# A change to a kernel

A Trainium2 kernel in Tile for eight cores. Each change is traced through the code before it is run; then its result is given, and at the end why.

## The inputs

From the reference program:

~~~python
kernel_name = 'mk_xattn_ffn_d2_seqx_r8_af16db'
~~~

The reference program's inputs, by name, type and shape, before any split over the cores:

~~~text
x: bfloat16 [32, 128, 128]
ctx_1024: bfloat16 [32, 128, 128]
mask_BxS2_fk1: bfloat16 [32, 128]
L0_xattn_Wq: bfloat16 [128, 128]
L0_xattn_bq: bfloat16 [128]
L0_xattn_Wk: bfloat16 [128, 128]
L0_xattn_bk: bfloat16 [128]
L0_xattn_Wv: bfloat16 [128, 128]
L0_xattn_bv: bfloat16 [128]
L0_xattn_Wo: bfloat16 [128, 128]
L0_xattn_bo: bfloat16 [128]
L0_ffn_gate_w: bfloat16 [32, 128]
L0_ffn_w1: bfloat16 [32, 128, 96]
L0_ffn_w3: bfloat16 [32, 128, 96]
L0_ffn_w2: bfloat16 [32, 96, 128]
L0_ffn_e_bias: bfloat16 [32]
L1_xattn_Wq: bfloat16 [128, 1024]
L1_xattn_Wk: bfloat16 [128, 1024]
L1_xattn_Wv: bfloat16 [128, 1024]
L1_xattn_Wo: bfloat16 [1024, 128]
L1_ffn_gate_w: bfloat16 [128, 8]
L1_ffn_w1: bfloat16 [8, 128, 64]
L1_ffn_w3: bfloat16 [8, 128, 64]
L1_ffn_w2: bfloat16 [8, 64, 128]
L1_ffn_ws1: bfloat16 [128, 128]
L1_ffn_ws3: bfloat16 [128, 128]
L1_ffn_ws2: bfloat16 [128, 128]
~~~

## The kernel

This version passes the check below. Parts that the changes do not touch are left out, as marked.

~~~python
from contextlib import contextmanager
import concourse.bass as bass
import concourse.tile as tile
from concourse import mybir
from concourse.kernels.custom_comms.operand import DstId, remote_transfer
from concourse.libnrt import PhysicalAddress, get_dma_mask_from_physical, logical_to_physical_core_id
F32 = mybir.dt.float32
BF = mybir.dt.bfloat16
HF = mybir.dt.float16
I32 = mybir.dt.int32
ACTF = mybir.ActivationFunctionType
ALU = mybir.AluOpType
AX = mybir.AxisListType
NB = 4
S = 128
D = 128
T = NB * S
H = 16
def input_shard_spec():
    c = ("core_a", "core_b", "hbm")
    return {
        "x": (c, None, None),
        "ctx_1024": (c, None, None),
        "mask_BxS2_fk1": (c, None),
    }
def route_to_rank0(arm):
    rank = arm.logical % 8
    first = arm.logical - rank
    phys = [logical_to_physical_core_id(first + r, arm.node_id_4 & 1, trn_type="TRN2") for r in range(8)]
    masks = [get_dma_mask_from_physical(p, phys[0]) for p in phys]
    assert phys[rank] == arm.pa.phys, (phys, arm)
    return rank, PhysicalAddress.from_phys(phys[0]), masks[rank], sum(m.bit_count() for m in masks)
NUDGE = [
    273, 3, -1486, 1422, 3909, 424, 4580, -608, 974, -4098, -110, -19582, -1129, -161, -707, 6121, 758, 2406, 2108,
# ... lines 35 to 69 left out
    def __init__(self, rec, name, shape, dtype, cls=None, ready=0.0, ordered=False):
        self.rec, self.name, self.shape, self.dtype, self.cls = rec, name, list(shape), dtype, cls
        self.ready, self.ordered = ready, ordered
        self.tile = None
        self.slot = None
# ... lines 75 to 97 left out
    def resolve(self):
        return self[:].resolve()
class View:
    def __init__(self, v, chain, lo, hi, n, p):
        self.v, self.chain, self.lo, self.hi, self.n, self.p = v, chain, lo, hi, n, p
    def then(self, f):
        return View(self.v, self.chain + [f], self.lo, self.hi, self.n, self.p)
    def __getitem__(self, idx):
        return self.then(lambda t: t[idx])
    def rearrange(self, *a, **k):
        return self.then(lambda t: t.rearrange(*a, **k))
    def to_broadcast(self, shape):
        return self.then(lambda t: t.to_broadcast(shape))
    def resolve(self):
        t = self.v.tile
        for f in self.chain:
            t = f(t)
        return t
def bc(view, axis, n):
    def f(ap):
        a = ap.unsqueeze(axis)
        shape = list(a.shape)
        shape[axis] = n
        return a.to_broadcast(shape)
    return view.then(f)
class Op:
    def __init__(self, engine):
        self.engine, self.calls, self.reads, self.writes, self.cost, self.after = engine, [], [], [], 0.0, []
        self.cols = self.work = 0.0
        self.rows = (128, 128)
        self.boost = 0.0
        self.options = None
class Engine:
    def __init__(self, rec, key, real):
        self._rec, self._key, self._real = rec, key, real
    def __getattr__(self, method):
        def call(*a, **k):
            return self._rec.record(self._key, getattr(self._real, method), method, a, k)
        return call
LAT = {("PE", "PE"): 0, ("PE", "ACT"): 210, ("PE", "DVE"): 210, ("PE", "POOL"): 210,
       ("ACT", "ACT"): 150, ("DVE", "DVE"): 125, ("POOL", "POOL"): 110}
PE_FAST, PE_LONG, PE_SLOW = 0.417, 0.513, 0.834
PE_TICK, PE_BUSY = 3413.0, 3350.0
BOOST = 1000.0
WARM = 12
EXP, SILU = ACTF.Exp, ACTF.Silu
PLAN = [(EXP, [("attn0", 0), ("attn0", 1)]), (SILU, [("ffn0", 0), ("ffn0", 1)]),
        (EXP, [("attn1", 0), ("attn1", 1)]), (SILU, [("ffn1", 0), ("ffn1", 1)])]
HOLD = False
GROUP = 2
VIA = (1, 4, 7, 10)
LEAN = {"DVE": 0.0}
def gap(a, engine, data):
    if a.engine == engine and not data:
        return 0
    return LAT.get((a.engine, engine), 130)
class Recorder:
    def __init__(self, tc, slots):
        nc = tc.nc
        self.tc, self.ops, self.blk, self.slots = tc, [], None, slots
        self.eng = {k: Engine(self, k, r) for k, r in
                    (("DVE", nc.vector), ("ACT", nc.scalar), ("POOL", nc.gpsimd), ("PE", nc.tensor))}
        self.boost = 0.0
        self.filler = None
# ... lines 162 to 196 left out
    def record(self, key, fn, method, a, k):
        out = k.get("out", a[0] if a else None)
        ins_ = [x for x in list(a) + list(k.values()) if isinstance(x, View) and x is not out]
        op = self.blk if self.blk is not None else Op(key)
        op.boost = self.boost
        assert op.engine == key
        op.calls.append((fn, a, k))
        if key == "PE":
            rhs = k.get("rhs")
            n, p = (rhs.n, rhs.p) if rhs is not None else (128, 128)
            op.cols += max(55, n if p == 128 else 0.62 * n if p in (32, 64) else n)
            op.work += n * p / 128
# ... lines 209 to 213 left out
        op.writes.append(out)
        if self.blk is None:
            self.ops.append(op)
        return op
    def either(self, op, key, method, /, *a, **k):
        if op.options is None:
            op.options = {op.engine: (op.calls, op.cost)}
        out = k.get("out", a[0] if a else None)
        ins_ = [x for x in list(a) + list(k.values()) if isinstance(x, View) and x is not out]
        op.options[key] = ([(getattr(self.eng[key]._real, method), a, k)], self.cost(key, method, out, ins_, a, k))
        return op
    def copy(self, out, in_):
        self.either(self.eng["DVE"].tensor_copy(out, in_), "ACT", "copy", out, in_)
    @contextmanager
    def block(self, engine="PE"):
        self.blk = op = Op(engine)
        yield op
        self.blk = None
        self.ops.append(op)
    def dependencies(self):
        writers, readers = {}, {}
        for o in self.ops:
            o.preds = {}
            for v in o.reads:
                for w, lo, hi in writers.get(v.v, ()):
                    if w is not o and lo <= v.hi and v.lo <= hi:
                        o.preds[w] = True
            for v in o.writes:
                for w, lo, hi in writers.get(v.v, ()):
                    if w is not o and lo <= v.hi and v.lo <= hi:
                        o.preds.setdefault(w, False)
                for r, lo, hi in readers.get(v.v, ()):
                    if r is not o and lo <= v.hi and v.lo <= hi:
                        o.preds.setdefault(r, False)
            for p in o.after:
# ... lines 249 to 251 left out
            for v in o.writes:
                ws = [w for w in writers.get(v.v, []) if not (v.lo <= w[1] and w[2] <= v.hi)]
                writers[v.v] = ws + [(o, v.lo, v.hi)]
                readers[v.v] = [r for r in readers.get(v.v, []) if r[0] is o or not (v.lo <= r[1] and r[2] <= v.hi)]
    def schedule(self):
        self.dependencies()
# ... lines 258 to 280 left out
        def ready_at(o, e):
            return max([loaded[o]] + [p.end + gap(p, e, l) for p, l in o.preds.items()])
        while ready:
# ... lines 284 to 288 left out
            for e in self.eng:
# ... lines 290 to 313 left out
                if cands:
                    t = min(c[0] for c in cands)
                    est, o = max((c for c in cands if c[0] <= t + 60), key=lambda c: c[1].prio)
                    if best is None or est < best[0]:
                        best = (est, o, e)
            assert best is not None, "no slot for any ready call"
            est, o, e = best
            if o.options:
# ... lines 322 to 363 left out
    def in_order(self):
# ... lines 365 to 369 left out
        for i, o in enumerate(self.ops):
            used = dict.fromkeys(x.v for x in o.reads + o.writes)
            for v in used:
                if v.cls and v.slot is None:
                    v.slot = free[v.cls].pop(0)
            for v in used:
# ... lines 376 to 378 left out
    def emit(self, order, place):
        def real(x):
            return x.resolve() if isinstance(x, View) else x
        for o in order:
            for v in [x.v for x in o.writes]:
                if v.tile is None:
                    v.tile = place(v)
            for fn, a, k in o.calls:
                fn(*[real(x) for x in a], **{n: real(x) for n, x in k.items()})
        self.ops = []
def kernel(tc, ins, outs):
    nc = tc.nc
    out = outs[0]
    R = Recorder(tc, {"a": 7, "pt": 16, "sg": 6, "tt": 6, "at": 4, "on": 3, "us": 3})
    DV, AC, PO, PE = R.eng["DVE"], R.eng["ACT"], R.eng["POOL"], R.eng["PE"]
    with tc.sbuf_pool(name="const", bufs=1) as cp, tc.sbuf_pool(name="ring", bufs=1) as rp_, \
# ... lines 395 to 397 left out
        def place(v):
            if v.cls in ("a", "m"):
                return pp.tile(v.shape, v.dtype, name="%s%d" % (v.cls, v.slot), tag="%s%d" % (v.cls, v.slot))
            if v.cls:
                return rp_.tile(v.shape, v.dtype, name="%s%d" % (v.cls, v.slot), tag="%s%d" % (v.cls, v.slot))
            raise AssertionError(v.name)
        def sb(name, shape, dtype, ready=0.0):
            i = occurrence.get(name, 0)
            occurrence[name] = i + 1
            v = fixed.get((name, i))
            if v is None:
                v = fixed[(name, i)] = V(R, name, shape, dtype, ready=ready)
                v.tile = cp.tile(list(shape), dtype, name="%s_%d" % (name, i))
            return v
        def ring(cls, shape, dtype):
            return V(R, cls, shape, dtype, cls=cls)
        def pa(dtype=F32):
            return V(R, "a", [128, 512 if dtype == F32 else 1024], dtype, cls="a")
        def pm(dtype=F32, ordered=False):
            return V(R, "m", [128, 512 if dtype == F32 else 1024], dtype, cls="a", ordered=ordered)
        ybank = V(R, "y", [128, 512], F32, ordered=True)
        ybank.tile = pp.tile([128, 512], F32, name="ybank")
        spare = V(R, "spare", [128, 512], F32)
        spare.tile = ybank.tile
        def py():
            return ybank
# ... lines 424 to 445 left out
        SY, SC = nc.sync, nc.scalar
# ... lines 447 to 485 left out
        jmask = sb("jmask", [128, 4], F32)
        early = sb("early", [128, 8, 2 * D], BF)
        every = sb("every", [128, 8, NB * D + 2], BF)
        xb = sb("xb", [128, NB, D], F32)
# ... lines 490 to 492 left out
        message = cp.tile([128, NB * D + 2], BF, name="message")
        xo = V(R, "xo", [128, NB, D], BF)
        xo.tile = message[:, 0:NB * D].rearrange("p (a b) -> p a b", a=NB)
        okb = V(R, "okb", [128, 2], BF)
        okb.tile = message[:, NB * D:]
        recs = sb("recs", [128, 2, NB, H], F32)
        k1T = sb("k1T", [128, 8, T], HF)
# ... lines 500 to 517 left out
        def transpose(out_, in_, p=128):
            PE.transpose(out_, in_, (ident if in_.v.dtype == BF else identh)[0:p, 0:p])
        def two(t, hf):
            return t[:, 2 * hf:2 * hf + 2, :].rearrange("p a b -> p (a b)")
        def layernorm_T(src, hf, perm=False, masked=False):
            st = sb("st", [128, 2, 6], F32)
            mv = sb("mv", [128, 2, 2], F32)
            rstd = sb("rstd", [128, 2], F32)
            xh = sb("xh", [128, 2, D], HF)
            for i in range(2):
                DV.bn_stats(st[:, i, :], src[:, 2 * hf + i, :])
            for i in range(2):
                DV.bn_aggr(mv[:, i, :], st[:, i, :])
# ... lines 531 to 535 left out
            for i in range(2):
                a_ = (xh[:, i, :], src[:, 2 * hf + i, :], mv[:, i, 0:1], rstd[:, i:i + 1])
                R.either(DV.tensor_scalar(*a_, op0=ALU.subtract, op1=ALU.mult),
                         "POOL", "tensor_scalar", *a_, op0=ALU.subtract, op1=ALU.mult)
# ... lines 540 to 548 left out
            return xT
        def warm(w, n, src, cols=512):
            for _ in range(n):
                PE.matmul(w[:, 256:256 + cols], lhsT=ones[:, 0:128], rhs=src[:, 0:cols], start=True, stop=True)
        def prelude():
            DV.memset(ones[:], 1.0)
# ... lines 555 to 634 left out
        def table(func, after):
            e = AC.activation(tiny[:], tiny[:], func)
            e.cost = 1400.0
            e.after = list(after)
            return [e]
# ... lines 640 to 675 left out
        def qproj0(hf, xT):
            qp = pm()
            PE.matmul(qp[:, 0:256], lhsT=w0T[:, 0, :], rhs=xT[:], start=True, stop=True)
            qT = sb("qT", [128, 256], HF)
            R.either(DV.tensor_scalar(qT[:], qp[:, 0:256], bqkf[:, 0:1], None, op0=ALU.add),
                     "ACT", "activation", qT[:], qp[:, 0:256], ACTF.Identity, bias=bqkf[:, 0:1])
            return qT
        def scores0(b, qT, slow=False):
            c = slice((b % 2) * 128, (b % 2) * 128 + 128)
            heads = []
            for i in range(4):
                r = slice(32 * i, 32 * i + 32)
                heads.append([(qT[r, c], km[r, b // 2, j, c]) for j in range(4)])
            return softmax_num(heads, 500, float(8.0 ** -0.5), slow, [] if slow else ready)
        def av0(op, b, pts):
            for g in range(4):
                with R.block():
                    for h in range(4 * g, 4 * g + 4):
                        c = (h % 4) * 128
                        o = (b % 2) * 144 + h * 9
                        PE.matmul(op[:, o:o + 9], lhsT=pts[g][:, c:c + 128], rhs=v0[:, b, h, :], start=True, stop=True)
# ... lines 697 to 700 left out
            on = sb("on", [128, 256], HF)
# ... lines 702 to 713 left out
        def kv1():
            for c in range(8):
                t = pm()
                PE.matmul(t[:], lhsT=wk1[:, c * 128:(c + 1) * 128], rhs=ctxmT[:], start=True, stop=True)
                R.copy(k1T[:, c, :], t[:])
            for b in range(NB):
                for i in range(2):
                    t = pm()
                    PE.matmul(t[:], lhsT=ctxmT[:, b * 128:(b + 1) * 128], rhs=wv1[:, i * 512:(i + 1) * 512], start=True, stop=True)
                    o = v1[:, b, i * 512:(i + 1) * 512]
                    R.either(AC.mul(o, t[:], maskf[:, b:b + 1]), "DVE", "tensor_scalar", o, t[:], maskf[:, b:b + 1], None, op0=ALU.mult)
        def sigmoid(zp, n, name):
            th = sb("th" + name, [128, 2, n], F32)
            a = sb("sa" + name, [128, 2, 2, n], F32)
            r = sb("sr" + name, [128, 2, n], F32)
            AC.activation(th[:], zp, ACTF.Tanh, scale=0.125)
            AC.activation(a[:, 0], th[:], ACTF.Square, scale=1.0, bias=1.0)
            AC.activation(a[:, 1], th[:], ACTF.Square, scale=-1.0, bias=1.0)
            DV.tensor_tensor(a[:], a[:], a[:], op=ALU.mult)
            DV.tensor_tensor(r[:], a[:, 0], a[:, 1], op=ALU.add)
            DV.reciprocal(r[:], r[:])
            DV.tensor_tensor(r[:], r[:], a[:, 0], op=ALU.mult)
            return r
# ... lines 737 to 791 left out
            yp = py()
            for grp in range(4):
                tt = ring("tt", [128, 6, 256], HF)
                at = ring("at", [128, 6, 256], HF)
                for pr in range(3):
                    g, u = pa(), pa()
                    for t, w in ((g, f_w1), (u, f_w3)):
                        with R.block() as blk:
                            blk.after = list(almost) if after else []
                            for ii in range(2):
                                idx = grp * 6 + pr * 2 + ii
                                eh, ih = idx // 3, idx % 3
                                PE.matmul(t[:, ii * 256:(ii + 1) * 256], lhsT=w[:, eh * 384 + ih:eh * 384 + ih + 382:3], rhs=xT[:], start=True, stop=True)
                    sg = ring("sg", [128, 512], HF)
                    e = AC.activation(sg[:], g[:], ACTF.Silu)
                    e.after = list(after)
                    silus.append(e)
                    if (3 * grp + pr) in VIA:
                        us = ring("us", [128, 512], HF)
                        AC.copy(us[:], u[:])
                        u = us
                    a_ = (tt[:, 2 * pr:2 * pr + 2, :].rearrange("p a b -> p (a b)"), u[:], sg[:])
                    e = DV.tensor_tensor(*a_, op=ALU.mult)
                    if u.name == "us":
                        R.either(e, "POOL", "tensor_tensor", *a_, op=ALU.mult)
                for k in range(2):
                    o = at[:, 3 * k:3 * k + 3, :]
                    a_ = (tt[:, 3 * k:3 * k + 3, :], bc(cb[0][grp][:, k, :], 1, 3))
                    R.either(DV.tensor_tensor(o, *a_, op=ALU.mult), "POOL", "tensor_tensor", o, *a_, op=ALU.mult)
                    with R.block():
                        for kk in range(3):
                            idx = grp * 6 + 3 * k + kk
                            for i in range(2):
                                PE.matmul(yp[:, i * 128:(i + 1) * 128], lhsT=at[:, 3 * k + kk, i * 128:(i + 1) * 128],
                                          rhs=f_w2[:, idx // 3, idx % 3, :], start=(idx == 0 and i == 0), stop=(idx == 23), skip_group_check=True)
            DV.tensor_tensor(two(x2, hf), yp[:, 0:256], two(x1, hf), op=ALU.add)
        def qproj1(hf):
            xT = layernorm_T(x2, hf, perm=True, masked=True)
            qT = sb("q1T", [128, 8, 256], HF)
            for c in range(4):
                t = pa()
                with R.block():
                    for i in range(2):
                        PE.matmul(t[:, i * 256:(i + 1) * 256], lhsT=wq1[:, (2 * c + i) * 128:(2 * c + i + 1) * 128], rhs=xT[:], start=True, stop=True)
                o = qT[:, 2 * c:2 * c + 2, :].rearrange("p a b -> p (a b)")
                R.copy(o, t[:])
            return qT
        def scores1(b, qT, after, slow=False):
            pl = []
            c = slice((b % 2) * 128, (b % 2) * 128 + 128)
            for g in range(2):
                heads = []
                for ii in range(2):
                    r = slice(64 * ii, 64 * ii + 64)
                    heads.append([(qT[r, 4 * g + j, c], k1T[r, 4 * g + j, b * 128:(b + 1) * 128]) for j in range(4)])
                pl.append(softmax_num(heads, 400, 0.125, slow, after))
            return pl
        def av1(b, pl, oT, slow=False):
            bi = b % 2
            def pt(h):
                return pl[h // 8][h % 2][:, ((h % 8) // 2) * 128:((h % 8) // 2) * 128 + 128]
            dp = pm()
            rec = recs[:, 1, b, :]
            with R.block():
                for h in range(H):
                    PE.matmul(dp[:, h:h + 1], lhsT=pt(h), rhs=mask[:, b:b + 1], start=True, stop=True)
            if slow:
                z = sb("dz", [128, H], F32)
                DV.tensor_scalar(z[:], dp[:, 0:16], 0.0, None, op0=ALU.is_equal)
                DV.tensor_tensor(z[:], z[:], dp[:, 0:16], op=ALU.add)
                DV.reciprocal(rec, z[:])
            else:
                DV.reciprocal(rec, dp[:, 0:16])
            for g in range(2):
                op = pa()
                with R.block():
                    for h in range(8 * g, 8 * g + 8):
                        PE.matmul(op[:, (h % 8) * 64:(h % 8 + 1) * 64], lhsT=pt(h), rhs=v1[:, b, h * 64:(h + 1) * 64], start=True, stop=True)
                on = ring("on", [128, 512], HF)
                DV.tensor_tensor(on[:].rearrange("p (h d) -> p h d", h=8), op[:].rearrange("p (h d) -> p h d", h=8),
                                 bc(recs[:, 1, b, 8 * g:8 * g + 8], 2, 64), op=ALU.mult)
                tp = pm(HF)
                with R.block():
                    for c in range(4):
                        transpose(tp[:, 0:512].rearrange("d (i c p) -> d i c p", i=2, c=4)[:, :, c, :], on[:, c * 128:(c + 1) * 128])
                R.copy(oT[:, g, :, :, bi, :].rearrange("d i c p -> d (i c) p"), tp[:, 0:512].rearrange("d (k p) -> d k p", k=8))
        def wo1_proj(hf, oT):
            yp = pm(ordered=True)
            for g in range(2):
                with R.block():
                    for i in range(2):
                        for c in range(4):
                            PE.matmul(yp[:, i * 128:(i + 1) * 128], lhsT=oT[:, g, i, c, :, :].rearrange("d b p -> d (b p)"), rhs=wo1[:, 4 * g + c, :],
                                      start=(g == 0 and i == 0 and c == 0), stop=(g == 1 and c == 3), skip_group_check=True)
            DV.tensor_tensor(two(x3, hf), yp[:, 0:256], two(x2, hf), op=ALU.add)
        def ffn1(hf, xT, cb, after):
            tiles, sm = cb
            tt = sb("t1", [128, 5, 256], HF)
            at = sb("a1", [128, 4, 256], HF)
            yp = py()
            ysum = yp if sm is None else pm()
            for lo, hi in ((4, 5), (0, 2), (2, 4)):
                n = hi - lo
                w = n * 256
                g, u = pa(), pa()
                for t, wt in ((g, m_w1), (u, m_w3)):
                    with R.block() as blk:
                        blk.after = list(almost) if after else []
                        for k in range(n):
                            j = lo + k
                            PE.matmul(t[:, k * 256:(k + 1) * 256], lhsT=wt[:, j * 128:(j + 1) * 128], rhs=xT[:], start=True, stop=True)
                sg = ring("sg", [128, 512], HF)
                e = AC.activation(sg[:, 0:w], g[:, 0:w], ACTF.Silu)
                e.after = list(after)
                silus.append(e)
                if sm is not None:
                    us = ring("us", [128, 512], HF)
                    AC.copy(us[:, 0:w], u[:, 0:w])
                    u = us
                DV.tensor_tensor(tt[:, lo:hi, :].rearrange("p a b -> p (a b)"), u[:, 0:w], sg[:, 0:w], op=ALU.mult)
                src, y = tt, ysum
                if lo < 4:
                    src, y = at, yp
                    a_ = (at[:, lo:hi, :], tt[:, lo:hi, :], tiles[lo // 2])
                    e = DV.tensor_tensor(*a_, op=ALU.mult)
                    if sm is None:
                        R.either(e, "POOL", "tensor_tensor", *a_, op=ALU.mult)
                first = lo == 4 or (sm is not None and lo == 0)
                with R.block():
                    for k in range(lo, hi):
                        for i in range(2):
                            PE.matmul(y[:, i * 128:(i + 1) * 128], lhsT=src[:, k, i * 128:(i + 1) * 128], rhs=m_w2[:, k, :],
                                      start=(first and k == lo and i == 0), stop=(k == 3 or (k == 4 and sm is not None)), skip_group_check=True)
                if lo == 4 and sm is not None:
                    xs = sb("xs", [128, 256], F32)
                    DV.tensor_tensor(xs[:], ysum[:, 0:256], two(x3, hf), op=ALU.add)
            if sm is None:
                done[hf] = DV.tensor_tensor(two(xo, hf), yp[:, 0:256], two(x3, hf), op=ALU.add)
            else:
                for i in range(2):
                    DV.scalar_tensor_tensor(xo[:, 2 * hf + i, :], yp[:, i * 128:(i + 1) * 128], sm[:, i:i + 1], xs[:, i * 128:(i + 1) * 128], op0=ALU.mult, op1=ALU.add)
        q = prelude()
        started = []
        def stage(kind, hf):
            R.boost = BOOST * (1 - hf)
            if kind == "attn0":
                op = pm()
                for b in (2 * hf, 2 * hf + 1):
                    av0(op, b, scores0(b, q[hf]))
                if not started:
                    prep()
                    started.append(hf)
                fin0(hf, op)
            elif kind == "ffn0":
                xT = layernorm_T(x1, hf)
                ffn0(hf, xT, route(hf, xT, gate0T, 32, 4, "a", sel0, 8), ready)
            elif kind == "attn1":
                qT = qproj1(hf)
                oT = sb("oT1", [128, 2, 2, 4, 2, 64], HF)
                for b in (2 * hf, 2 * hf + 1):
                    av1(b, scores1(b, qT, ready), oT)
                wo1_proj(hf, oT)
            else:
                xT = layernorm_T(x3, hf)
                ffn1(hf, xT, route(hf, xT, g1, 8, 2, "b", sel1b if hf else sel1, 4, hf == 1), ready)
        ready, almost = [], []
        for n, (func, stages) in enumerate(PLAN):
            if n:
                almost = (exps + silus)[:-4]
                ready = table(func, exps + silus)
                exps.clear()
                silus.clear()
            for kind, hf in stages:
                stage(kind, hf)
            if n == 1:
                filled = list(ready)
            if n == 0:
                R.boost = 0.0
                kv1()
        rf = recs[:].rearrange("p l b h -> p (l b h)")
        ok1 = sb("ok1", [128, 2 * NB * H], F32)
        ok = sb("ok", [128, 1], F32)
        flag = sb("flag", [1, 1], I32)
        DV.tensor_scalar(ok1[:], rf, 1e-20, None, op0=ALU.is_le)
        DV.scalar_tensor_tensor(ok1[:], rf, 1e-30, ok1[:], op0=ALU.is_ge, op1=ALU.mult)
        DV.tensor_reduce(out=ok[:], in_=ok1[:], axis=AX.X, op=ALU.min)
        DV.tensor_copy(okb[:], ok[:].to_broadcast([128, 2]))
        t = pm()
        PE.matmul(t[0:1, 0:1], lhsT=okb[:, 0:1], rhs=ones[:, 0:1], start=True, stop=True)
        DV.tensor_copy(flag[:], t[0:1, 0:1])
        for r in range(8):
            for tile_ in (early, every):
                PO.memset(tile_[:, r, :], 128.0).after = filled
        DV.tensor_copy(okb[0:1, 1:2], flag[:])
        def send(src, tile_):
            with tc.collective(replica_groups=[list(range(8))], shared_outs=[tile_[:]], sems=1, alternate_barrier_sems=True) as cc:
                for arm in tc.SwitchCoreId([mybir.EngineType.Pool], n=256):
                    rank, to, mask_, total = route_to_rank0(arm)
                    cc.remote_dma_fused([remote_transfer(
                        dst_ids=[DstId(rid=to.rid, pnc=to.pnc)], dma_engine_mask=mask_, remote_sem=cc.sems[0].sem,
                        src=src, dst=tile_[:, rank, :])])
                    if rank == 0:
                        cc.wait_inc(cc.sems[0], total, acquire=[tile_[:]])
        def store(h, src):
            nc.sync.dma_start(out=out[:, :, :].flatten_outer_dims().rearrange("(r h p i) d -> h p r (i d)", r=8, h=2, i=2)[h], in_=src)
        ET = mybir.EngineType
        with tc.manual_schedule(engines={ET.PE, ET.Activation, ET.DVE, ET.Pool}):
            for o, nudge in zip(R.ops, NUDGE, strict=True):
                o.boost += nudge
            order = R.schedule()
            cut = 1 + max(n for n, o in enumerate(order) if o.engine == "POOL" or o is done[0])
            R.emit(order[:cut], place)
            send(message[:, 0:2 * D], early.tile)
            R.emit(order[cut:], place)
        store(0, early.tile[:])
        good = nc.values_load(flag.tile[0:1, 0:1], min_val=0, max_val=128)
        with tc.If(good < 128):
            occurrence.clear()
            for hf in range(2):
                qT = qproj0(hf, layernorm_T(x_sb, hf, perm=True))
                op = pm()
                for b in (2 * hf, 2 * hf + 1):
                    av0(op, b, scores0(b, qT, slow=True))
                fin0(hf, op)
                xT = layernorm_T(x1, hf)
                ffn0(hf, xT, route(hf, xT, gate0T, 32, 4, "a", sel0, 8), [])
                qT = qproj1(hf)
                oT = sb("oT1", [128, 2, 2, 4, 2, 64], HF)
                for b in (2 * hf, 2 * hf + 1):
                    av1(b, scores1(b, qT, [], slow=True), oT, slow=True)
                wo1_proj(hf, oT)
                xT = layernorm_T(x3, hf)
                ffn1(hf, xT, route(hf, xT, g1, 8, 2, "b", sel1b if hf else sel1, 4, hf == 1), [])
            R.emit(R.in_order(), place)
        send(message[:], every.tile)
        store(1, every.tile[:, :, 2 * D:NB * D])
        count = cp.tile([1, 1], I32, name="count")
        nc.vector.tensor_reduce(out=count[:], in_=every.tile[0:1, :, NB * D + 1], axis=AX.X, op=ALU.min)
        all_good = nc.values_load(count[0:1, 0:1], engines=[mybir.EngineType.SP], min_val=0, max_val=128)
        with tc.If(all_good < 128):
            store(0, every.tile[:, :, 0:2 * D])
~~~

## The check

Each version is built for the chip and then run in the instruction-level simulator with its race detector on. The run must end, and the outputs must be finite and agree with the reference within bounds. A version can fail by a data race, a semaphore race, a deadlock, NaN or inf, wrong values, a read of memory that it has not written, or a refusal by the build. The simulator fills memory that was never written with NaN and refuses most reads of bytes that still belong to an earlier tile. Tile gives a tile its slot at its first write; tiles of one tag take their slots in the order in which the code first writes them, while other ready work may be reordered; a deadlock over slots is found when the kernel is built.

## Change 1, to the kernel above

~~~diff
--- before.py
+++ after.py
@@ -1001,7 +1001,7 @@
             order = R.schedule()
             cut = 1 + max(n for n, o in enumerate(order) if o.engine == "POOL" or o is done[0])
             R.emit(order[:cut], place)
-            send(message[:, 0:2 * D], early.tile)
+            send(message[:, D:3 * D], early.tile)
             R.emit(order[cut:], place)
         store(0, early.tile[:])
         good = nc.values_load(flag.tile[0:1, 0:1], min_val=0, max_val=128)
~~~

### Trace

1. The diff has one hunk. In the first `send`, the source changes from `message[:, 0:2 * D]` to `message[:, D:3 * D]`, so columns 0..255 become 128..383. The width stays 256 bf16, 512 bytes per partition. The destination `early.tile`, its semaphore, the engine mask and the loop over cores are unaltered.

2. Shapes and legality. `message` is `[128, NB * D + 2]` = [128, 514] in bf16. Columns 128..383 lie inside the row, with a start offset of 256 bytes. The destination `tile_[:, rank, :]` is [128, 256], so the element counts agree for ranks 0 to 7. `total` depends only on the masks, so the increments and `cc.wait_inc(cc.sems[0], total, ...)` still match. No space is added. This part closes on the equal width.

3. Who writes the new source columns? `xo.tile = message[:, 0:NB * D].rearrange("p (a b) -> p a b", a=NB)` makes block a occupy columns 128a..128a+127. The new source is therefore blocks 1 and 2, where the old one was blocks 0 and 1. Columns 512 and 513 belong to `okb` and are not touched by this send.

4. The writer of block 1. For hf = 0 the `sm is None` branch runs `done[hf] = DV.tensor_tensor(two(xo, hf), ...)`. `two` takes `2 * hf:2 * hf + 2`, blocks 0 and 1, columns 0..255. The line `cut = 1 + max(... o.engine == "POOL" or o is done[0])` puts this call in `order[:cut]`. Block 1, columns 128..255, is written before the send in program order.

5. The writer of block 2. The hf = 1 stage calls route with `hf == 1` as its last argument, and its result supplies `sm`. The final branch for that half is `DV.scalar_tensor_tensor(xo[:, 2 * hf + i, :], ...)`: i = 0 writes block 2, columns 256..383, and i = 1 writes block 3. Does the cut include i = 0? The cut names `done[0]` and the last Pool call. The printed hf = 1 branch of `ffn1` gives no Pool choice when `sm` is set, and its final writes are DVE calls. `R.boost = BOOST * (1 - hf)` favours hf = 0 by 1000. The body of `schedule` is left out, so the exact position is not shown.

6. Could a Pool call come later than that write? The printed Pool memsets of `early` and `every` wait only on `filled`, the table call of the ffn0 phase, two phases earlier. Nothing makes them wait for the last hf = 1 result. The code splits emission around the send precisely because work remains after it, and the hf = 1 tail ends the dependency chain. Block 2 is therefore expected in `order[cut:]`.

7. What does the send read then? The writer of columns 256..383 is emitted after the send. Program order makes the later DVE write wait for the send's read rather than precede it, so this is not a race: the dependency is a write after a read. No printed line fills `message` beforehand; the memsets cover only `early` and `every`, and `okb` writes only columns 512..513. Parts of `prelude` are left out, but a printed write of block 2 exists only in `ffn1`. The transfer thus reads 128 columns that no instruction has written, which the simulator holds as NaN.

8. What if the schedule did place the hf = 1 result ahead of the cut? `store(0, early.tile[:])` sends the two blocks to the h = 0 half of the output, i = 0 and 1. It would receive blocks 1 and 2 in place of 0 and 1. `send(message[:], every.tile)` is followed by `store(1, every.tile[:, :, 2 * D:NB * D])`, which covers only the other half. The repair store runs only under `tc.If(all_good < 128)`; with all flags good it is skipped. The h = 0 half would be wrong on every schedule.

9. The remaining places. The second send, the flag reduction and the slow path use `message[:]` and unaltered columns. The waits are unchanged, so no hang arises.

10. Weighing. A pass has no route: even with all writes done the output rows are shifted. The first event met is expected to be the early transfer reading columns 256..383 before any write. Finite wrong values remain the alternative if the unseen schedule places block 2 early. The forecast is a read of unwritten memory.

Verdict before the run: it reads memory that it has not written, or goes out of bounds (chance of passing: 2 in 100).

### Result

The version read memory that it had not written, or went out of bounds.

~~~text
concourse.bass_interp.WorkerFailure: Worker process crashed during simulation: 1 (exit code 1), 2 (exit code 1), 4 (exit code 1), 7 (exit code 1), 8 (exit code 1)
Worker 1 raised RuntimeError: Attempt to read data for sbuf tensor message_169 (id: 40) accessed memory that's partially uninitialized
(The other workers' errors are in this exception's `raised`, and on stderr.)
~~~

## Why change 1 failed

Another version passed the same check. Against the failing version:

~~~diff
--- before.py
+++ after.py
@@ -989,7 +989,7 @@
                     rank, to, mask_, total = route_to_rank0(arm)
                     cc.remote_dma_fused([remote_transfer(
                         dst_ids=[DstId(rid=to.rid, pnc=to.pnc)], dma_engine_mask=mask_, remote_sem=cc.sems[0].sem,
-                        src=src, dst=tile_[:, rank, :])])
+                        src=src, dst=tile_[:, (rank + (tile_ is early.tile)) % 8, :])])
                     if rank == 0:
                         cc.wait_inc(cc.sems[0], total, acquire=[tile_[:]])
         def store(h, src):
@@ -1001,7 +1001,7 @@
             order = R.schedule()
             cut = 1 + max(n for n, o in enumerate(order) if o.engine == "POOL" or o is done[0])
             R.emit(order[:cut], place)
-            send(message[:, D:3 * D], early.tile)
+            send(message[:, 0:2 * D], early.tile)
             R.emit(order[cut:], place)
         store(0, early.tile[:])
         good = nc.values_load(flag.tile[0:1, 0:1], min_val=0, max_val=128)
~~~

The changed line `send(message[:, D:3 * D], early.tile)` sends columns 128..383 of `message`, which are blocks 1 and 2 of `xo`.

Only block 1 is guaranteed to be ready. `two(xo, hf)` with hf = 0 writes blocks 0 and 1, columns 0..255, and `cut` is set past `done[0]`. Block 2, columns 256..383, is written by `DV.scalar_tensor_tensor(xo[:, 2 * hf + i, :], ...)` with hf = 1, i = 0. The message "accessed memory that's partially uninitialized" on `message_169` shows that this write was emitted after the send, in `order[cut:]`. The message names the tensor but not the bytes; the passing version reads columns 0..255 at the same point without complaint, so the unwritten bytes lie in columns 256..383. Tile orders accesses by the sequence in which the code issues them, so the later write could only wait for the read.

The rule is the check's own: a read of SBUF that was never written, by a send such as this one, is refused. The repair puts `message[:, 0:2 * D]` back, exactly the two blocks that `done[0]` completes, so it cures the fault. Its other changed line moves each core's early blocks to slot `(rank + 1) % 8` of `early`; that alters where they land, not what the send reads, and has no part in the cure.

A chip was not run: whatever bytes lay there would go to `early` and through `store(0, early.tile[:])` into `out`, with block 1 in block 0's place. The store under `tc.If(all_good < 128)` replaces them only when a flag is low.

The trace in hindsight. The forecast was right. Steps 3 to 7 decided it: block 2 lies in columns 256..383, its writer belongs to hf = 1, and the cut protects only `done[0]`. Step 6 rested on the left-out body of `schedule` and on an expectation about order; the error settles that block 2 came after the send.

Two steps claim too much. Step 8 says the h = 0 half "would be wrong on every schedule", and step 10 that "a pass has no route". If any flag is below 128, `store(0, every.tile[:, :, 0:2 * D])` rewrites that half from the complete second send, so the values depend on the flags as well. The passing version points to a low flag in this check: it puts every core's early blocks in the next core's slot, and the only printed store that could then correct that half is the guarded one. Wrong values in `early` alone would then not have failed here; the refused read did.

To carry over. When a change moves the slice that an early send reads, map its columns to the call that writes each block, and check that the point where emission is cut comes after all of those calls.
